# A change to a kernel

A Trainium2 kernel in raw Bass. Each change is traced through the code before it is run; then its result is given, and at the end why.

## The inputs

From the reference program:

~~~python
kernel_name = 'mk_decoder_preln_d1_seqx_r8_245d09'
~~~

The reference program's inputs, by name, type and shape:

~~~text
x: float32 [8, 256, 128]
ctx_1024: float32 [8, 512, 128]
mask_Bx1xSxS2_bf1: bool [8, 1, 256, 512]
L0_attn_Wq: float32 [128, 128]
L0_attn_Wk: float32 [128, 128]
L0_attn_Wv: float32 [128, 128]
L0_attn_Wo: float32 [128, 128]
L0_xattn_Wq: float32 [128, 128]
L0_xattn_bq: float32 [128]
L0_xattn_Wk: float32 [128, 128]
L0_xattn_bk: float32 [128]
L0_xattn_Wv: float32 [128, 128]
L0_xattn_bv: float32 [128]
L0_xattn_Wo: float32 [128, 128]
L0_xattn_bo: float32 [128]
L0_ffn_keys: float32 [16, 128]
L0_ffn_w1: float32 [16, 512, 128]
L0_ffn_b1: float32 [16, 512]
L0_ffn_w2: float32 [16, 128, 512]
L0_ffn_b2: float32 [16, 128]
L0_ffn_rw: float32 [16, 128]
L0_ffn_rb: float32 [16]
~~~

## The kernel

This version passes the check below. Parts that the changes do not touch are left out, as marked.

~~~python
from contextlib import ExitStack
import numpy as np
import concourse.bass as bass
from concourse import mybir
F32 = mybir.dt.float32
F32R = mybir.dt.float32r
BF16 = mybir.dt.bfloat16
U8 = mybir.dt.uint8
ALU = mybir.AluOpType
ACT = mybir.ActivationFunctionType
AX = mybir.AxisListType.X
P = 128
B, N, D = 8, 256, 128
M = 512
H, HD = 16, 8
TN, TM = N // P, M // P
NT = B * TN
R, G = 4, H // 4
GP = G // 2
E, TOPK, FF = 16, 4, 512
FC = FF // P
CAP = B * N
SLOTS = 256
# ... lines 24 to 31 left out
def wait(eng, sem, value, apart=None):
# ... lines 33 to 36 left out
class Chain:
    def __init__(self, eng, sem, apart=None):
        self.apart = apart
        self.eng, self.sem, self.base, self.n, self.loop0, self.per = eng, sem, 0, 0, None, None
# ... lines 41 to 45 left out
    def link(self, ins):
        self.step(ins)
        self.sync()
# ... lines 49 to 57 left out
def decoder_block(nc, a, out):
    with ExitStack() as ctx:
        def sb(name, shape, dt=F32):
            return ctx.enter_context(nc.sbuf_tensor(name, shape, dt))
        def sem(name):
            return ctx.enter_context(nc.semaphore(name))
        X = sb("X", [P, NT, D])
# ... lines 65 to 69 left out
        bn_mv = sb("bn_mv", [P, NT, 2])
        ln_sd = sb("ln_sd", [P, NT])
        ln_rs = sb("ln_rs", [P, NT])
        ln_t = sb("ln_t", [P, NT])
# ... lines 74 to 95 left out
        ln_var, ln_dev, xn_rdy = sem("ln_var"), sem("ln_dev"), sem("xn_rdy")
# ... lines 97 to 108 left out
        def ln_vector(dve, ch):
# ... lines 110 to 120 left out
            for t in range(NT):
                dve.tensor_scalar(XN[:, t, :], X[:, t, :], bn_mv[:, t, 0:1], ln_rs[:, t:t + 1],
                                  ALU.subtract, ALU.mult).then_inc(xn_rdy, 1)
        def ln_scalar(act):
            act.wait_ge(ln_var, 1)
            act.activation(ln_sd[:, :], bn_mv[:, :, 1], ACT.Sqrt, bias=eps_c[:, 0:1]).then_inc(ln_dev, 1)
        def ln_tensor(pe):
            for t in range(NT):
                pe.wait_ge(xn_rdy, t + 1)
# ... lines 130 to 141 left out
        at = [0]
# ... lines 143 to 147 left out
        XN = over_Y([NT, D], "t d", t=NT)
# ... lines 149 to 152 left out
        A0 = over_Y([NT, 2 * H], "t h", t=NT)
        A1 = over_Y([NT, 2 * H], "t h", t=NT)
        A2 = over_Y([NT, 2 * H], "t h", t=NT)
        VF = sS("VF", [NT, H, VW])
# ... lines 157 to 160 left out
        UQT, UKT = sS("UQT", [2, G, N], F32R), sS("UKT", [2, G, N], F32R)
        HIk, LOk = sS("HIk", [NT, D], F32R), sS("LOk", [NT, D])
        NF = sS("NF", [NT, 2 * H, 2])
        QG, KG = sS("QG", [NT, H, 5]), sS("KG", [NT, H, 5])
        UQ, UK = sS("UQ", [TN, H, 32], F32R), sS("UK", [TN, H, 32], F32R)
        GQ, GK = sS("GQ", [TN, H, 8], F32R), sS("GK", [TN, 4 * (H * 8 + 8)], F32R)
# ... lines 167 to 175 left out
        def d_count(n):
            return sum(m % H in EVAC for m in range(n + 1))
# ... lines 178 to 182 left out
        WR = 8
        W = sB("W", [WR, TM, N])
        OTX = sB("OT", [2, 2, N])
        QFT2 = sB("QFT2", [G, N], F32R)
        MBT = sB("MBT", [2, TM, N], BF16)
        keysT, rwT, rb_b = sB("keysT", [E]), sB("rwT", [E]), sB("rb", [E])
        kw, ksq, lc = sB("kw", [E]), sB("ksq", [E]), sB("lc", [E])
# ... lines 190 to 210 left out
        PAST, PASTN, MAPF, MAPI = sB("PAST", [E]), sB("PASTN", [E]), sB("MAPF", [4]), sB("MAPI", [2], I32)
# ... lines 212 to 215 left out
        topX, sX = sub_arena("X")
        XNx = sX("XN", [NT, D])
        QX = XNx
        xnTx = sX("xnT", [NT * P])
        QFT = sX("QFT", [G, N], F32R)
        junk = sX("junk", [TN, M], BF16)
        MX = sX("MX", [TN, H])
# ... lines 223 to 226 left out
        QF, KF = sX("QF", [TN, H, 32], F32R), sX("KF", [TM, H, 32], F32R)
        VX = sX("VX", [2, TM, H, VW])
# ... lines 229 to 231 left out
        KFT = sX("KFT", [2, G, M], F32R)
        topX.close()
        ve2_rdy, lnv2_rdy, r2_rdy, hl_rdy, bo_rdy = (sem("ve2_rdy"), sem("lnv2_rdy"), sem("r2_rdy"), sem("hl_rdy"),
                                                     sem("bo_rdy"))
        wx_in, x_const = sem("wx_in"), sem("x_const")
        c_in, m_in, mt_in = ([sem(f"{n}_in{i}") for i in range(2)] for n in ("c", "m", "mt"))
        t_full, t_act, t_dve = sem("t_full"), sem("t_act"), sem("t_dve")
# ... lines 239 to 241 left out
        mx_full = [sem(f"mx_full{i}") for i in range(4)]
        mx_rdy, e_full, e_rdy = sem("mx_rdy"), sem("e_full"), sem("e_rdy")
# ... lines 244 to 246 left out
        W2_EARLY = 8
# ... lines 248 to 255 left out
        ZT = W[:, :, :, :].rearrange("p a b c -> p (a b c)").rearrange("p (q j t d) -> p q j t d", q=NT // 4, j=TOPK, t=4)
        topF.close()
        topB.close()
        TB = NT // 4
# ... lines 260 to 274 left out
        z_in = [sem(f"z_in{i}") for i in range(TB)]
        z_sum, out_done = sem("z_sum"), sem("out_done")
        HS = H
        E_BANKS = (slot[0], slot[1])
# ... lines 279 to 297 stand in the diff
            return 2 * (hs // 2 ^ 1), hs % 2
        MAX_BANKS = 2
# ... lines 300 to 309 stand in the diff
        def t_count(i):
            on_dve = on_vector(T_ORDER[i][0])
            return (t_dve if on_dve else t_act), sum(on_vector(x) == on_dve for x, _ in T_ORDER[:i + 1])
        def t_emptied(*x):
            return t_count(T_AT[x])
        def t_bank(*x):
            return BANKS[T_ORDER[T_AT[x]][1]]
        def t_before(*x):
            same = [i for i in range(T_AT[x]) if T_ORDER[i][1] == T_ORDER[T_AT[x]][1]]
            return t_count(same[-1]) if same else (t_act, 0)
        def normal_rows(eng, c):
# ... lines 321 to 323 left out
            for tt in range(TN):
                t = TN * c + tt
                eng.tensor_scalar(ROW[:, p, tt, :, 0:D], X[:, t, :].unsqueeze(1).broadcast_to([P, TOPK, D]),
                                  bn_mv[:, t, 0:1], RSTD[:, tt:tt + 1], ALU.subtract, ALU.mult).then_inc(row_rdy, 1)
# ... lines 328 to 331 left out
        def _(sp):
            x_t = a["x"].rearrange("b (t p) d -> p (b t) d", p=P)
            for q in range(4):
                sp.dma_start(X[:, 4 * q:4 * q + 4, :], x_t[:, 4 * q:4 * q + 4, :]).then_inc(x_in, 16)
            for j, n in enumerate(WEIGHTS[:3]):
                sp.dma_start(wqkv[:, j * D:(j + 1) * D], a[n]).then_inc(w_in, 16)
            sp.dma_start(wo_s[:, :], a["woT_s"]).then_inc(w_in, 16)
            sp.wait_ge(blank_rdy, 1)
            for e in range(E + 1):
                sp.dma_start(rows[e * CAP:(e + 1) * CAP, :].rearrange("(n p i) c -> p n (i c)", p=P, i=2),
                             blank[:, :, :].rearrange("p i c -> p (i c)").unsqueeze(1)
                             .broadcast_to([P, CAP // SLOTS, 2 * RW])).then_inc(fill_done, 16)
            sp.wait_ge(s_tfull, B * STI)
            sp.dma_start(wq_x[:, :], a["wqT_x"]).then_inc(wx_in, 16)
            sp.dma_start(wkv_x[:, 0:D], a["wkT_x"]).then_inc(wx_in, 16)
            sp.dma_start(wkv_x[:, D:2 * D], a["wvT_x"]).then_inc(wx_in, 16)
            sp.dma_start(wo_x[:, :], a["woT_x"]).then_inc(wx_in, 16)
            for dst, n in ((bq_x[:, :], "bq_x"), (bkv_x[:, 0:D], "bk_x"), (bkv_x[:, D:2 * D], "bv_x"),
                           (bo_x[:, :], "bo_x")):
                sp.dma_start(dst, a[n].partition_broadcast(P)).then_inc(wx_in, 16)
            m_t = a["mask"].rearrange("b (t p) m -> b p t m", p=P)
            mT_t = a["maskT"].rearrange("b (t p) q -> b p t q", p=P)
            for c in range(2):
                sp.dma_start(CT[:, c], a["ctxT"][c]).then_inc(c_in[c], 16)
                sp.dma_start(M8[:, c], m_t[c]).then_inc(m_in[c], 16)
                sp.dma_start(MT8[:, c], mT_t[c]).then_inc(mt_in[c], 16)
            sp.wait_ge(s_done, B)
            sp.wait_ge(fill_done, 16 * (E + 1))
            for dst, src in ((keysT[:, :], a["keysT"]), (rwT[:, :], a["rwT"]), (rb_b[:, :], a["rb"].partition_broadcast(P)),
                             (B1[:], a["b1"])):
                sp.dma_start(dst, src).then_inc(rw_in, 16)
            w2_t = a["w2T"].rearrange("e (c p) d -> e p c d", p=P)
# ... lines 364 to 370 stand in the diff
                    sp.wait_ge(t_full, T_AT["kv1", c - 2] + 1)
                    sp.dma_start(CT[:, p], a["ctxT"][c]).then_inc(c_in[p], 16)
                    sp.wait_ge(mb_rdy, c - 1)
                    sp.dma_start(M8[:, p], m_t[c]).then_inc(m_in[p], 16)
                    sp.wait_ge(mbt_rdy, c - 1)
                    sp.dma_start(MT8[:, p], mT_t[c]).then_inc(mt_in[p], 16)
# ... lines 377 to 384 stand in the diff
            sp.wait_ge(pv_done, R * G * B)
            sp.dma_start(B2B[:, :], a["b2"].rearrange("e d -> (e d)").partition_broadcast(P)).then_inc(b2_in, 16)
            sp.wait_ge(map_rdy, 1)
            for s in sent:
                sp.wait_ge(s, 16 * TN * TOPK * (B // 2))
            for t in range(TILES):
                s = t % NR
                wait(sp, rout[s], 32 * (t // NR))
                at = sp.value_load(MAPI[t:t + 1, 1:2], min_val=0, max_val=(E + 1) * CAP - SLOTS)
                sp.dma_start(RIN[:, s], rows[bass.ds(at, SLOTS), :].rearrange("(p i) c -> p i c", i=2)).then_inc(rin[s], 16)
            for s in range(NR):
                sp.wait_ge(rout[s], 32 * len(range(s, TILES, NR)))
            for q in range(TB):
                for j in (0, 2):
                    sp.dma_start(ZT[:, q, j], picks[j * CAP + q * 512:j * CAP + q * 512 + 512, :]
                                 .rearrange("(t p) d -> p t d", p=P)).then_inc(z_in[q], 16)
            o_t = out.rearrange("b (t p) d -> p (b t) d", p=P)
            for q in range(TB):
                sp.wait_ge(z_sum, q + 1)
                sp.dma_start(o_t[:, 4 * q:4 * q + 4, :], X[:, 4 * q:4 * q + 4, :]).then_inc(out_done, 16)
            sp.wait_ge(out_done, 16 * TB)
        @block.gpsimd
        def _(g):
            ch = Chain(g, pool_step, apart_g)
            ch.step(g.memset(eps_c[:, :], EPS))
            ch.link(g.memset(blank[:, :, :], 0.0))
            ch.link(g.memset(blank[:, :, D:D + 1], float(1 << 22)))
            g.sem_inc(blank_rdy, 1)
            ch.link(g.memset(ident[:, :], 0.0))
            ch.link(g.affine_select(out=ident[:, :], in_=ident[:, :], compare_op=ALU.not_equal, fill=1.0,
# ... lines 415 to 429 left out
            def features(b):
# ... lines 431 to 438 left out
                g.tensor_copy(UK[:, :, :, 26:28], NF[:, bt, H:2 * H, :]).then_inc(s_feat, 1)
                transposed("GK")
                for tt in range(TN):
                    g.tensor_copy(GK[:, tt].rearrange("p (v x) -> p v x", v=4)[:, :, 0:H * 8]
# ... lines 443 to 447 left out
                g.tensor_copy(UQ[:, :, :, 24:26], NF[:, bt, 0:H, :]).then_inc(s_feat, 1)
                transposed("GQ")
                g.tensor_copy(GQ[:, :, :, 0:5], QG[:, bt]).then_inc(s_feat, 1)
            def add_root(k):
                g.wait_ge(root_rdy, k + 1)
                for n in range(R * k, R * k + R):
                    g.tensor_tensor(Y[:, n % YR], Y[:, n % YR], Zr[:, n % ZR], ALU.add).then_inc(f_rdy, 1)
            def heads(x):
                return x.rearrange("p t (h d) -> p t h d", d=HD)
            def values(c):
                wait(g, pv_done, R * G * (c - 1))
                g.wait_ge(*t_emptied("kv1", c))
                g.tensor_copy(VX[:, c % 2, :, :, 0:8], heads(VST[:, :, :])).then_inc(vx_rdy, 1)
            def q_features(c, half):
                if c:
                    g.wait_ge(t_full, T_AT[("s0", "s1")[half], c - 1] + 1)
                cols, hs = slice(64 * half, 64 * half + 64), slice(8 * half, 8 * half + 8)
                g.wait_ge(hl_rdy, 2 * (c // 2) + 2)
# ... lines 466 to 470 left out
            def k_features(c):
                if c:
                    g.wait_ge(t_full, T_AT["k3", c - 1] + 1)
                g.wait_ge(k_rdy, c * 2 + 2)
                g.tensor_copy(KF[:, :, :, 0:8], heads(KV[:, :, :])).then_inc(kf_rdy, 1)
                g.wait_ge(kf_rdy, c * 3 + 1)
                g.tensor_copy(KF[:, :, :, 16:24], KF[:, :, :, 0:8]).then_inc(kf_rdy, 1)
                g.tensor_tensor(KF[:, :, :, 8:16], heads(KV[:, :, :]), KF[:].bitcast(F32)[:, :, :, 0:8],
                                ALU.subtract).then_inc(kf_rdy, 1)
            g.wait_ge(hi_rdy, 3)
            g.tensor_tensor(LOq[:], QKV[:, :, 0:D], HQ, ALU.subtract).then_inc(lo_rdy, 1)
# ... lines 482 to 484 left out
            for b in range(B + 1):
                if b:
                    add_root(G * b - G)
                if b + 1 < B:
                    features(b + 1)
                if b == B - 1:
# ... lines 491 to 493 left out
                    ch.sync()
                    ch.step(g.memset(KF[:].bitcast(F32)[:, :, :, 24:26], 1.0))
                    for p in range(2):
                        ch.step(g.memset(VX[:, p, :, :, 8:9], 1.0))
# ... lines 498 to 513 stand in the diff
            g.wait_ge(fill_done, 16 * (E + 1))
            ch.step(g.memset(ones[:, :], 1.0))
            ch.step(g.memset(ones_bf[:, :], 1.0))
            ch.link(g.memset(tri_bf[:, :], 1.0))
            ch.step(g.affine_select(out=tri_bf[:, :], in_=tri_bf[:, :], compare_op=ALU.is_gt, fill=0.0,
# ... lines 519 to 522 left out
            ch.step(g.iota(PAD[:], pattern=[[SLOTS, TILES], [1, 2]], base=TOPK * CAP, channel_multiplier=2))
            ch.link(g.iota(part_i[:, :], pattern=[[0, 1]], base=0, channel_multiplier=1))
            for dst, src in ((iota_f, iota_i), (step_f, step_i), (first_f, first_i), (part_f, part_i), (NEXT, first_i)):
                ch.step(g.tensor_copy(dst[:, :], src[:, :]))
            ch.step(g.tensor_copy(PAD_F[:], PAD[:]))
# ... lines 528 to 534 stand in the diff
                g.iota(AT_I[:], pattern=[[P, TN], [CAP, TOPK]], base=c * N, channel_multiplier=1).then_inc(at_rdy, 1)
                g.wait_ge(at_rdy, c + 1)
                g.tensor_copy(ROW[:, p, :, :, D], AT_I[:]).then_inc(row_id, 1)
                g.wait_ge(row_id, c + 1)
# ... lines 539 to 548 left out
            for b in range(B):
                if b + 1 < B:
                    q_features(b + 1, 1)
                if b >= 3:
                    send(b - 3, 1)
                if b + 1 < B:
                    values(b + 1)
# ... lines 556 to 561 stand in the diff
                if b:
                    normal_rows(g, b - 1)
            send(B - 3, 1)
            for c in (B - 2, B - 1):
# ... lines 566 to 576 left out
        def _(act):
# ... lines 578 to 580 left out
            for t in range(0, NT, 2):
# ... lines 582 to 591 left out
            def item_copy(b, n):
# ... lines 593 to 596 left out
                if n == 0:
                    wait(act, y_rdy, H * (b - 1))
# ... lines 599 to 605 left out
            def evacuate(b, h):
                if not 0 <= b < B:
                    return
                n = b * H + h
# ... lines 610 to 612 left out
            def root(b, g):
                if not 0 <= b < B:
                    return
                k = G * b + g
# ... lines 617 to 619 left out
            def log(b, g):
                if not 0 <= b < B:
                    return
                k = G * b + g
# ... lines 624 to 626 left out
            def exponential(b, g):
                if not 0 <= b < B:
                    return
                k = G * b + g
# ... lines 631 to 633 left out
            def out_copy(b, q):
                if not 0 <= b < B:
                    return
                act.wait_ge(pv_full, R * (G * b + 2 * q + 2))
                wait(act, turn_full, 2 * b + q)
                act.copy(OT[:, :, :], ops[:, :, :]).then_inc(o_rdy, 1)
            def t_copy(n, c):
                src = t_bank(n, c)
                act.wait_ge(t_full, T_AT[n, c] + 1)
                if n == "nx":
                    ins = act.copy(xnTx[:, 512 * c:512 * c + 512], src)
                elif n == "n3":
                    ins = act.copy(XT3[:, :], src[:, 0:TN * P])
                elif n[0] == "k":
# ... lines 648 to 653 left out
            def weights_x(b, hs):
# ... lines 655 to 657 left out
                wait(act, pv_done, R * (b * G + u // 2 - 1))
                at = 2 * u % WR
                act.activation(W[:, at:at + 2, 2 * j:2 * j + 2, :].rearrange("p h t n -> p h (t n)"),
                               E_BANKS[k % 2][:, :, :], ACT.Exp, scale=SCALE).then_inc(e_rdy, 1)
            def out_copy_x(b, q):
                act.wait_ge(pv_done, R * (b * G + 2 * q + 2))
                if b:
                    act.wait_ge(t_full, T_AT[("turn0", "turn1")[q], b - 1] + 1)
# ... lines 666 to 679 left out
            def inverse_root_x(k):
                v = slice(*PARTS[k])
                act.wait_ge(ve2_rdy, k + 1)
                act.activation(ln_rs[:, v], ln_sd[:, v], ACT.Ln).then_inc(lnv2_rdy, 1)
                act.wait_ge(lnv2_rdy, k + 1)
                act.activation(ln_rs[:, v], ln_rs[:, v], ACT.Exp, scale=-0.5).then_inc(r2_rdy, 1)
            for b in range(-2, B + 1):
# ... lines 687 to 693 left out
                if b == B:
                    t_copy("q0", 0)
                    t_copy("q1", 0)
# ... lines 697 to 709 left out
                if b == B - 1:
                    inverse_root_x(0)
# ... lines 712 to 717 left out
                if 0 <= b < B - 1:
                    act.preload_act_table_set("sqrt_and_others")
                root(b + 1, 0)
                item_copy(b + 2, 3)
# ... lines 722 to 728 stand in the diff
            for b in range(B):
                here = t_loop(b)
                for hs in range(HS):
                    weights_x(b, hs)
                    if b and hs == 3:
                        out_copy_x(b - 1, 1)
                    if hs == 11:
                        out_copy_x(b, 0)
                    if b + 1 < B and hs == 2:
# ... lines 738 to 743 stand in the diff
                        if at == hs and not on_vector((n, c)):
                            t_copy(n, c)
            t_copy("n3", B - 2)
            out_copy_x(B - 1, 1)
# ... lines 748 to 772 left out
            at = stage_high(0)
            x_high(0)
            for t in range(TILES):
# ... lines 776 to 778 left out
                gelus(t, at)
                at = after
            for s in range(NR):
                act.wait_ge(rout[s], 32 * len(range(s, TILES, NR)))
            for q in range(TB):
# ... lines 784 to 787 left out
        def _(pe):
# ... lines 789 to 791 left out
            for t in range(NT):
# ... lines 793 to 797 left out
            pe.wait_ge(qkv_even, NT // 2)
            pe.wait_ge(qkv_odd, NT // 2)
            def s_item(b, n):
# ... lines 801 to 808 left out
                elif what[0] == "G":
                    parts = [(j, tt, GK[:, tt, (int(what[2]) + j) * H * 8:(int(what[2]) + j + 1) * H * 8])
# ... lines 811 to 818 left out
            def scores(b, h):
                n, p = b * H + h, b % 2
# ... lines 821 to 833 left out
            def product(b, g):
                if not 0 <= b < B:
                    return
                k = b * G + g
# ... lines 838 to 843 left out
                for kt in range(TN):
                    for r in range(R):
                        h = R * g + r
                        ins = pe.matmul(ops[32 * r:32 * r + VW, g % 2, :], VF[:, TN * b + kt, h, :],
                                        Y[:, (b * H + h) % YR, kt * N:(kt + 1) * N], start=(kt == 0), stop=(kt == TN - 1))
# ... lines 849 to 874 left out
                                    start=True, stop=True)
                ins.then_inc(pj_full, 1)
            def item(n, c):
                p, dst = c % 2, t_bank(n, c)
# ... lines 879 to 885 stand in the diff
                    for t in range(4):
                        ins = pe.matmul(dst[:, t * P:(t + 1) * P], xnTx[:, (4 * c + t) * P:(4 * c + t + 1) * P],
                                        wq_x[:, :], start=True, stop=True)
                elif n in ("kv0", "kv1"):
# ... lines 890 to 894 left out
                elif n in ("k0", "k1", "k2", "k3"):
# ... lines 896 to 900 left out
                elif n in ("q0", "q1", "s0", "s1"):
# ... lines 902 to 911 left out
                elif n == "ks":
# ... lines 913 to 915 left out
                elif n == "n3":
# ... lines 917 to 919 left out
                elif n in ("turn0", "turn1"):
# ... lines 921 to 926 left out
                elif n == "lg":
                    pe.wait_ge(*t_emptied("n3", c))
# ... lines 929 to 932 left out
                elif n == "tr":
# ... lines 934 to 946 left out
                ins.then_inc(t_full, 1)
            KEYS_AT = (((0,), (1,), (2,), (3,)), ((), (0, 1), (2,), (3,)))
            def maxima(c, hs):
                h0, t = pair(hs)
                n = c * HS + hs
                if hs % 4 == 0:
                    pe.wait_ge(*t_emptied(f"k{hs // 4}", c))
                if hs % 8 == 0:
                    pe.wait_ge(*t_emptied(f"q{hs // 8}", c))
                for i in range(2):
                    h = h0 + i
                    g, r = h // R, slice(32 * (h % R), 32 * (h % R) + 24)
                    wait(pe, mx_rdy, 2 * n + i + (1 - 2 * MAX_BANKS if c == 0 else -1))
                    pe.matmul(max_bank(c, hs, i)[0], QFT[r, g, t * P:(t + 1) * P], KFT[r, c % 2, g, :],
                              start=True, stop=True).then_inc(max_bank(c, hs, i)[1], 1)
            def scores_x(b, hs):
                u, j = hs // 2, hs % 2
                k, g, p = b * HS + hs, u // 2, b % 2
                E = E_BANKS[k % 2]
                if hs == 0:
                    pe.wait_ge(mbt_rdy, b + 1)
                if hs % 8 == 0:
                    pe.wait_ge(*t_emptied(f"s{hs // 8}", b))
# ... lines 970 to 983 left out
            def product_x(b, g, t):
                k = b * G + g
# ... lines 986 to 1000 left out
            for b in range(B):
                product(b - 2, 2)
                product(b - 2, 3)
                for h in range(H):
# ... lines 1005 to 1011 left out
                    for n in ITEMS_AFTER.get(h, ()):
                        s_item(b + 1, n)
                    if b == B - 1 and h in (6, 7):
# ... lines 1015 to 1017 left out
                        item(("kv0", "kv1")[h - 6], 0)
# ... lines 1019 to 1027 left out
            item("k0", 0)
            item("k1", 0)
            product(z, 0)
            turn(z - 1, 1)
            item("k2", 0)
            item("k3", 0)
            turn_back(z - 1)
# ... lines 1035 to 1048 stand in the diff
            pe.wait_ge(*t_emptied("pq", 0))
            pe.wait_ge(*t_emptied("q1", 0))
            for hs in range(HS):
                maxima(0, hs)
# ... lines 1053 to 1055 left out
                    turn_back(z)
                if hs == 6:
                    project(z)
                for ((n, c), _), at in zip(T_NEXT, T_NEXT_AT):
# ... lines 1060 to 1067 stand in the diff
                for hs in range(HS):
                    scores_x(b, hs)
                    for t in KEYS_AT[hs // 4 % 2][hs % 4]:
                        if hs >= 4:
                            product_x(b, hs // 4 - 1, t)
                        elif b:
                            product_x(b - 1, G - 1, t)
                    for (n, c), at in here:
                        if at == hs:
                            item(n, c)
            for t in range(TM):
                product_x(B - 1, G - 1, t)
            for n, c in T_TAIL:
                item(n, c)
# ... lines 1082 to 1110 left out
            pe.wait_ge(mx_rdy, 2 * H * B)
            pe.wait_ge(e_rdy, HS * B)
            pe.wait_ge(*t_emptied("tr", B))
# ... lines 1114 to 1126 left out
        def _(dve):
# ... lines 1128 to 1138 left out
            for t in range(1, NT, 2):
# ... lines 1140 to 1146 left out
            ch.step(dve.tensor_scalar(A0, NRM, -1.0, 1.0, ALU.mult, ALU.add))
            dve.wait_ge(hi_rdy, 2)
            ch.step(dve.scalar_tensor_tensor(out=LOk[:], in0=K, scalar=-2.0, in1=HIk[:].bitcast(F32),
                                             op0=ALU.mult, op1=ALU.subtract))
            ch.sync()
            ch.step(dve.tensor_tensor(NF[:, :, :, 1], NRM, NF[:, :, :, 0], ALU.subtract))
            ch.link(dve.tensor_scalar(A1, A0, 0.0, None, ALU.is_equal))
            ch.link(dve.tensor_tensor(A2, A0, A1, ALU.add))
            ch.step(dve.tensor_scalar(A1, A1, -1.0, 1.0, ALU.mult, ALU.add))
            ch.link(dve.reciprocal(NRM, A2))
            ch.link(dve.tensor_tensor(A1, A1, NRM, ALU.mult))
            qa, ka = slice(0, H), slice(H, 2 * H)
# ... lines 1159 to 1161 left out
            ch.step(dve.tensor_scalar(KG[:].bitcast(F32R)[:, :, :, 0], A1[:, :, ka], 2.0, None, ALU.mult))
            ch.step(dve.tensor_scalar(KG[:, :, :, 3], A0[:, :, ka], 0.0, BIG, ALU.is_le, ALU.mult))
            ch.step(dve.tensor_scalar(KG[:, :, :, 4], A0[:, :, ka], 0.0, BIG, ALU.is_ge, ALU.mult))
            ch.sync()
            ch.step(dve.tensor_copy(QG[:, :, :, 1], QG[:, :, :, 0]))
            ch.step(dve.tensor_tensor(QG[:, :, :, 2], A1[:, :, qa], QG[:, :, :, 0], ALU.subtract))
            ch.step(dve.scalar_tensor_tensor(out=KG[:, :, :, 1], in0=A1[:, :, ka], scalar=2.0, in1=KG[:, :, :, 0],
                                             op0=ALU.mult, op1=ALU.subtract))
# ... lines 1170 to 1172 left out
            def s_back_at(b, k):
                if not 0 <= b < B:
                    return
                if k == 0:
# ... lines 1177 to 1180 left out
                    dve.tensor_tensor(On[:].rearrange("p t (h d) -> p (t h) d", d=HD), o[:, :, 0:8],
                                      rec[:].rearrange("p t h -> p (t h)").unsqueeze(2).broadcast_to([P, TN * H, HD]),
                                      ALU.mult).then_inc(on_rdy, 1)
                elif k == 1:
                    dve.wait_ge(tr_full, b + 1)
                    dve.tensor_copy(OnT[:, :], bps[:, 0:N]).then_inc(ont_rdy, 1)
                else:
                    dve.wait_ge(pj_full, b + 1)
                    xb = X[:, bass.ts(b, TN), :]
# ... lines 1190 to 1201 left out
            def excess_of(n):
                if n % R == 0:
                    wait(dve, pv_full, n - YR + R)
                if n % H in EVAC:
                    dve.wait_ge(*u_count(n))
                    dve.wait_ge(d_rdy, d_count(n))
                    dve.scalar_tensor_tensor(out=Y[:, n % YR], in0=slot[n % 2][:, 1, :], scalar=2.0 / DENOM_MIN,
                                             in1=FB[:, n % FR], op0=ALU.min, op1=ALU.mult).then_inc(y_rdy, 1)
                else:
                    dve.wait_ge(g_rdy, g_count(n))
                    dve.scalar_tensor_tensor(out=Y[:, n % YR], in0=slot[n % 2][:, 0, :], scalar=0.0,
                                             in1=FB[:, n % FR], op0=ALU.max, op1=ALU.mult).then_inc(y_rdy, 1)
            def square(b, h):
# ... lines 1215 to 1220 left out
                dve.scalar_tensor_tensor(out=Zr[:, n % ZR:n % ZR + 2, :], in0=v, scalar=2.0, in1=v,
                                         op0=ALU.add, op1=ALU.mult).then_inc(z_rdy, 1)
            def keys_values(name, c):
                n = int(name[2])
                dve.wait_ge(t_full, T_AT[name, c] + 1)
# ... lines 1226 to 1231 left out
                dve.tensor_tensor(VST[:, 2 * n:2 * n + 2, :], src[:, :, D:2 * D],
                                  bkv_x[:, D:2 * D].unsqueeze(1).broadcast_to([P, 2, D]), ALU.add).then_inc(t_dve, 1)
            def mask_q(c):
                dve.wait_ge(m_in[c % 2], 16 * (c // 2 + 1))
                dve.tensor_scalar(MB[:, c % 2], M8[:, c % 2], 1.0, BIG, ALU.subtract, ALU.mult).then_inc(mb_rdy, 1)
            def maximum(c, hs):
# ... lines 1238 to 1241 left out
                for i in range(2):
                    wait(dve, mx_rdy, 2 * n + i - 1)
                    bank, full, count = max_bank(c, hs, i)
                    dve.wait_ge(full, count)
                    dve.tensor_tensor_reduce(out=junk[:, i, :], in0=bank, in1=MB[:, c % 2, t, :], scale=1.0,
                                             scalar=-3.0e38, op0=ALU.add, op1=ALU.max,
                                             accum_out=MX[:, t, h0 + i:h0 + i + 1]).then_inc(mx_rdy, 1)
            def shift(c, half):
                hs = slice(8 * half, 8 * half + 8)
                dve.wait_ge(mx_rdy, c * (2 * H) + H * (half + 1))
                dve.wait_ge(t_full, T_AT[("q0", "q1")[half], c] + 1)
                dve.tensor_scalar(QF[:, :, hs, 24], MX[:, :, hs], -1.0, None,
                                  ALU.mult).then_inc(qmax_rdy, 1)
                dve.wait_ge(qmax_rdy, c * 2 + half + 1)
                dve.scalar_tensor_tensor(out=QF[:, :, hs, 25], in0=MX[:, :, hs], scalar=-1.0, in1=QF[:].bitcast(F32)[:, :, hs, 24],
                                         op0=ALU.mult, op1=ALU.subtract).then_inc(q2_rdy, 1)
            rch = Chain(dve, rt_step)
            def stats(c):
                dve.wait_ge(*t_emptied("proj", c))
                for t in range(TN * c, TN * c + TN):
                    rch.step(dve.bn_stats(bn_st[:, t, :], X[:, t, :]))
                rch.sync()
                for t in range(TN * c, TN * c + TN):
                    rch.step(dve.bn_aggr(bn_mv[:, t, :], bn_st[:, t, :]))
                rch.sync()
                dve.tensor_scalar(VE[:, :], bn_mv[:, TN * c:TN * c + TN, 1], EPS, None, ALU.add).then_inc(ve_rdy, 1)
            def refine(c):
                dve.wait_ge(r0_rdy, c + 1)
                wait(dve, row_rdy, TN * c)
                rch.link(dve.tensor_tensor(RT_[:, :], R0[:, :], R0[:, :], ALU.mult))
                rch.link(dve.tensor_tensor(RT_[:, :], RT_[:, :], VE[:, :], ALU.mult))
                rch.link(dve.tensor_scalar(RT_[:, :], RT_[:, :], -0.5, 1.5, ALU.mult, ALU.add))
                dve.tensor_tensor(RSTD[:, :], R0[:, :], RT_[:, :], ALU.mult).then_inc(rs_rdy, 1)
            def choose(c):
                if c == 0:
                    dve.wait_ge(rt_const, 1)
                dve.wait_ge(t_full, T_AT["lg", c] + 1)
                dve.tensor_tensor(LG[:], t_bank("lg", c)[:, 0:TN * E].rearrange("p (t e) -> p t e", e=E),
                                  lc[:, :].unsqueeze(1).broadcast_to([P, TN, E]), ALU.add).then_inc(t_dve, 1)
                dve.wait_ge(*t_emptied("lg", c))
# ... lines 1282 to 1286 left out
                dve.tensor_tensor(D4[:], TOP[:, :, 0:TOPK], TOP[:, :, 0:1].broadcast_to([P, TN, TOPK]),
                                  ALU.subtract).then_inc(d4_rdy, 1)
                rch.sync()
            def chosen(c):
                rch.link(dve.tensor_copy(TOPF[:], TOPI[:]))
# ... lines 1292 to 1299 left out
            def weigh(c):
                dve.wait_ge(x4_rdy, c + 1)
                rch.link(dve.tensor_reduce(SM[:, :], EX4[:, :, :], AX, ALU.add))
                rch.link(dve.reciprocal(RS[:, :], SM[:, :]))
                dve.tensor_tensor(ROW[:, c % 2, :, :, D + 1], EX4[:, :, :], RS[:, :].unsqueeze(2).broadcast_to([P, TN, TOPK]),
                                  ALU.mult).then_inc(wgt_rdy, 1)
            def place(c):
                rch.link(dve.tensor_tensor(POSB[:], bps[:, N:N + TN * E].rearrange("p (t e) -> p t e", e=E),
                                           NEXT[:, :].unsqueeze(1).broadcast_to([P, TN, E]), ALU.add))
                dve.tensor_tensor(NEXT[:, :], bps[:, N + TN * E:N + TN * E + E], NEXT[:, :], ALU.add).then_inc(t_dve, 1)
                for tt in range(TN):
                    rch.step(dve.tensor_tensor(POSQ[:, tt], EQ[:, tt], POSB[:, tt].unsqueeze(1).broadcast_to([P, TOPK, E]),
                                               ALU.mult))
                rch.sync()
                rch.link(dve.tensor_reduce(POSF[:, :, :].rearrange("p t j -> p (t j)"),
# ... lines 1315 to 1317 left out
            def tile_map():
                dve.wait_ge(*t_emptied("tr", B))
                rch.step(dve.tensor_tensor(LOW[:], iota_f[:, :].unsqueeze(2).broadcast_to([P, E, E]),
                                           iota_f[:, :].unsqueeze(1).broadcast_to([P, E, E]), ALU.is_ge))
                rch.link(dve.tensor_tensor(CNT[:, :], NEXT[:, :], first_f[:, :], ALU.subtract))
                rch.link(dve.tensor_tensor(CMP[:], CNT[:, :].unsqueeze(2).broadcast_to([P, E, 8]),
                                           step_f[:, :].unsqueeze(1).broadcast_to([P, E, 8]), ALU.is_gt))
                rch.link(dve.tensor_reduce(TILE_N[:, :], CMP[:], AX, ALU.add))
                rch.link(dve.tensor_tensor(LOWN[:], LOW[:], TILE_N[:, :].unsqueeze(1).broadcast_to([P, E, E]), ALU.mult))
                rch.link(dve.tensor_reduce(END[:, :], LOWN[:], AX, ALU.add))
                rch.link(dve.tensor_scalar(PAST[:, :], END[:, :], part_f[:, 0:1], None, ALU.is_le))
                rch.step(dve.tensor_tensor(PASTN[:, :], PAST[:, :], TILE_N[:, :], ALU.mult))
                rch.link(dve.tensor_reduce(MAPF[:, 3:4], PAST[:, :], AX, ALU.add))
                rch.step(dve.tensor_scalar(MAPF[:, 0:1], MAPF[:, 3:4], float(E - 1), None, ALU.min))
                rch.link(dve.tensor_reduce(MAPF[:, 1:2], PASTN[:, :], AX, ALU.add))
                rch.link(dve.tensor_tensor(MAPF[:, 2:3], part_f[:, :], MAPF[:, 1:2], ALU.subtract))
                rch.link(dve.tensor_scalar(MAPF[:, 2:3], MAPF[:, 2:3], float(CAP // SLOTS - 1), float(SLOTS), ALU.min, ALU.mult))
                rch.link(dve.scalar_tensor_tensor(out=MAPF[:, 1:2], in0=MAPF[:, 3:4], scalar=float(CAP),
                                                  in1=MAPF[:, 2:3], op0=ALU.mult, op1=ALU.add))
                dve.tensor_copy(MAPI[:, :], MAPF[:, 0:2]).then_inc(map_rdy, 1)
            def back_at(n, b):
                dve.wait_ge(t_full, T_AT[n, b] + 1)
                if n in ("turn0", "turn1"):
                    q = int(n[4])
                    o = t_bank(n, b).rearrange("p (t h x) -> p t h x", t=TN, x=32)
# ... lines 1343 to 1345 left out
                    dve.tensor_tensor(On[:, :, 64 * q:64 * q + 64].rearrange("p t (h d) -> p t h d", d=HD), o[:, :, :, 0:8],
                                      rq.unsqueeze(3).broadcast_to([P, TN, H // 2, HD]), ALU.mult).then_inc(t_dve, 1)
                elif n == "tr":
                    if b < B:
                        i = dve.tensor_copy(OnT[:, :], bps[:, 0:N])
                        if b == 0:
                            i.then_inc(t_dve, 1)
                    if b:
                        place(b - 1)
                else:
                    xb = X[:, bass.ts(b, TN), :]
                    if b == 0:
                        dve.wait_ge(bo_rdy, len(PARTS))
                    dve.tensor_tensor(xb, bps[:, 0:N].rearrange("p (t d) -> p t d", t=TN), xb,
                                      ALU.add).then_inc(t_dve, 1)
            def stats_x(k):
                lo, hi = PARTS[k]
                dve.wait_ge(s_done, hi // TN)
                for t in range(lo, hi):
                    ch.step(dve.bn_stats(bn_st[:, t, :], X[:, t, :]))
                ch.sync()
                for t in range(lo, hi):
                    ch.step(dve.bn_aggr(bn_mv[:, t, :], bn_st[:, t, :]))
                ch.sync()
                dve.tensor_scalar(ln_sd[:, lo:hi], bn_mv[:, lo:hi, 1], EPS, None, ALU.add).then_inc(ve2_rdy, 1)
            def normal_x(k):
                v = slice(*PARTS[k])
                dve.wait_ge(r2_rdy, k + 1)
# ... lines 1374 to 1381 stand in the diff
                dve.wait_ge(t_full, T_AT["nx", q] + 1)
                dve.tensor_copy(xnTx[:, 512 * q:512 * q + 512], t_bank("nx", q)).then_inc(t_dve, 1)
            def query(q):
                v = slice(4 * q, 4 * q + 4)
                dve.wait_ge(t_full, T_AT["pq", q] + 1)
                dve.tensor_tensor(QX[:, v, :], t_bank("pq", q).rearrange("p (t d) -> p t d", d=D),
                                  bq_x[:, :].unsqueeze(1).broadcast_to([P, 4, D]), ALU.add).then_inc(t_dve, 1)
                dve.wait_ge(*t_emptied("pq", q))
                dve.wait_ge(s_feat, B * FEATS)
                dve.tensor_copy(HIq[:, v], QX[:, v, :]).then_inc(hl_rdy, 1)
                dve.wait_ge(hl_rdy, 2 * q + 1)
                dve.tensor_tensor(LOq[:, v], QX[:, v, :], HIq[:, v].bitcast(F32), ALU.subtract).then_inc(hl_rdy, 1)
            def first_features():
                dve.wait_ge(x_const, 1)
                dve.wait_ge(hl_rdy, 2)
                for f, src, n in ((0, HIq[:, 0:TN].bitcast(F32), 1), (8, HIq[:, 0:TN].bitcast(F32), 1), (16, LOq[:, 0:TN], 10)):
                    dve.tensor_copy(QF[:, :, :, f:f + 8], src.rearrange("p t (h d) -> p t h d", d=HD)).then_inc(qf_rdy, n)
            def first_keys(j):
                dve.wait_ge(t_full, T_AT[f"k{j}", 0] + 1)
                dve.tensor_copy(KFT[:, 0, j, :], t_bank(f"k{j}", 0)).then_inc(t_dve, 1)
# ... lines 1402 to 1438 left out
            stats_x(0)
            first_keys(0)
            first_keys(1)
            s_back_at(B - 2, 0)
            first_keys(2)
            first_keys(3)
            mask_q(0)
# ... lines 1446 to 1461 stand in the diff
                if h == 4:
                    keys_values("kv1", 1)
                if h == 5:
                    s_back_at(B - 1, 1)
# ... lines 1466 to 1486 stand in the diff
                for hs in range(HS):
                    if b + 1 < B:
                        maximum(b + 1, hs)
                        if hs in (7, 15):
# ... lines 1491 to 1493 left out
                    for (n, c), at in here:
                        if at == hs and n in ("kv0", "kv1"):
                            keys_values(n, c)
                        elif at == hs and n in ("turn0", "turn1", "tr", "proj"):
# ... lines 1498 to 1503 stand in the diff
                        weigh(b - 2)
                    if b and hs == 12:
                        stats(b - 1)
                    if b and hs == 14:
# ... lines 1508 to 1523 left out
            def stage_low(t):
                e = dve.value_load(MAPI[t:t + 1, 0:1], min_val=0, max_val=E - 1)
                dve.wait_ge(w1_high, t + 1)
                dve.tensor_tensor(W1l[:, t % 2, :], W1[:, bass.ds(e * FF, FF)], W1h[:, t % 2, :].bitcast(F32),
                                  ALU.subtract).then_inc(w1_low, 1)
                return e
            def x_low(t):
                dve.wait_ge(x_hi, t + 1)
                dve.tensor_tensor(xTl[:, t % 2, :], tps[t % 2][:, 0:SLOTS], xTh[:, t % 2, :].bitcast(F32),
                                  ALU.subtract).then_inc(x_lo, 1)
            def weigh_out(t, e):
# ... lines 1535 to 1542 left out
                dve.tensor_tensor(ROUT[:, s], ROUT[:, s], RIN[:, s, :, D + 1:D + 2].broadcast_to([P, 2, D]),
                                  ALU.mult).then_inc(y_rdy2, 1)
            dve.wait_ge(map_rdy, 1)
            dve.wait_ge(pv_done, R * G * B)
            dve.wait_ge(b2_in, 16)
            at = []
            for t in range(2):
                x_low(t)
                at.append(stage_low(t))
            for t in range(TILES):
                if t + 2 < TILES:
                    x_low(t + 2)
                    at.append(stage_low(t + 2))
                weigh_out(t, at[t])
            for q in range(TB):
                dve.wait_ge(z_in[q], 16 * TOPK)
                xq = X[:, 4 * q:4 * q + 4, :]
                for j in range(TOPK):
                    i = dve.tensor_tensor(xq, ZT[:, q, j], xq, ALU.add)
                    if j < TOPK - 1:
                        rch.link(i)
# ... lines 1564 to 1589 left out
~~~

## The check

Each version is built for the chip and then run in the instruction-level simulator with its race detector on. The run must end, and the outputs must be finite and agree with the reference within bounds. A version can fail by a data race, a semaphore race, a deadlock, NaN or inf, wrong values, a read of memory that it has not written, or a refusal by the build. The simulator fills memory that was never written with NaN and refuses most reads of bytes that still belong to an earlier tile.

## Change 1, to the kernel above

~~~diff
--- before.py
+++ after.py
@@ -279,19 +279,20 @@
         BANKS = {"t": bps[:, :], "m0": tps[0][:, :], "m1": tps[1][:, :], "e0": slot[0][:, 0, :],
                  "e1": slot[0][:, 1, :], "e2": slot[1][:, 0, :], "e3": slot[1][:, 1, :]}
         PARTS = ((0, 12), (12, 16))
+        ns_rdy, xg_rdy = sem("ns_rdy"), sem("xg_rdy")
         T_FIRST = ((("kv0", 0), "m0"), (("kv1", 0), "m1"), (("k0", 0), "m0"), (("k1", 0), "m1"), (("k2", 0), "m0"),
-                   (("k3", 0), "m1"), (("nx", 0), "e0"), (("nx", 1), "e1"), (("nx", 2), "m0"), (("pq", 0), "m1"),
-                   (("pq", 1), "e2"), (("pq", 2), "e3"), (("q0", 0), "e0"), (("q1", 0), "e1"))
+                   (("k3", 0), "m1"), (("nx", 0), "e0"), (("pq", 0), "e1"), (("q0", 0), "e2"), (("q1", 0), "e3"))
         T_NEXT = ((("kv0", 1), "e2"), (("kv1", 1), "e3"), (("k0", 1), "e2"), (("k1", 1), "e3"), (("s0", 0), "e2"),
-                  (("nx", 3), "e3"), (("k2", 1), "e2"), (("pq", 3), "e3"), (("q0", 1), "e2"), (("ks", 0), "e3"))
-        T_NEXT_AT = (2, 3, 7, 8, 9, 11, 12, 13, 14, 14)
+                  (("k2", 1), "e3"), (("q0", 1), "e2"))
+        T_NEXT_AT = (2, 3, 8, 9, 10, 12, 13)
+        T_EXTRA = {0: (("nx", 1, 2), ("pq", 1, 4), ("ks", 0, 7), ("nx", 2, 9), ("pq", 2, 11)), 1: (("nx", 3, 2), ("pq", 3, 4))}
         T_LOOP = (("s1", 0, 0), ("k3", 1, 1), ("n3", -2, 2), ("turn0", -1, 3), ("lg", -2, 4), ("q1", 1, 5),
                   ("kv0", 2, 6), ("turn1", -1, 7), ("kv1", 2, 8), ("tr", -1, 9), ("s0", 1, 10), ("proj", -1, 11),
                   ("k0", 2, 12), ("k1", 2, 13), ("q0", 2, 14), ("k2", 2, 15))
         T_TAIL = (("turn0", B - 1), ("n3", B - 2), ("lg", B - 2), ("turn1", B - 1), ("tr", B - 1), ("proj", B - 1),
                   ("n3", B - 1), ("lg", B - 1), ("tr", B))
         DVE_KINDS = ("kv0", "kv1", "turn0", "turn1", "lg", "tr", "proj", "ks", "pq")
-        DVE_ITEMS = (("k0", 0), ("k1", 0), ("k2", 0), ("k3", 0), ("nx", 0), ("nx", 1), ("nx", 2))
+        DVE_ITEMS = (("k0", 0), ("k1", 0), ("k2", 0), ("k3", 0), ("nx", 0))
         def on_vector(x):
             return x[0] in DVE_KINDS or x in DVE_ITEMS
         def pair(hs):
@@ -300,10 +301,11 @@
         def max_bank(c, hs, i):
             if c == 0:
                 j = hs % MAX_BANKS
-                return BANKS[("m", "e")[j] + str(i)], mx_full[2 * j + i], hs // MAX_BANKS + 1
+                return BANKS[("e", "m")[j] + str(i)], mx_full[2 * j + i], hs // MAX_BANKS + 1
             return BANKS["m" + str(i)], mx_full[i], HS // MAX_BANKS + (c - 1) * HS + hs + 1
         def t_loop(b):
-            return [((n, b + d), hs) for n, d, hs in T_LOOP if 0 <= b + d < B]
+            own = [((n, b + d), hs) for n, d, hs in T_LOOP if 0 <= b + d < B]
+            return sorted(own + [((n, c), hs) for n, c, hs in T_EXTRA.get(b, ())], key=lambda x: x[1])
         T_ORDER = (list(T_FIRST) + list(T_NEXT) + [(x, "t") for b in range(B) for x, _ in t_loop(b)]
                    + [(x, "t") for x in T_TAIL])
         T_AT = {x: i for i, (x, _) in enumerate(T_ORDER)}
@@ -364,7 +366,6 @@
             def load_w2(e):
                 sp.dma_start(W2[:, e * FC * D:(e + 1) * FC * D].rearrange("p (c d) -> p c d", c=FC), w2_t[e]
                              ).then_inc(w2_in, 16)
-            sp.wait_ge(hl_rdy, 2 * TB)
             for c in range(1, B):
                 p = c % 2
                 if c >= 2:
@@ -377,8 +378,11 @@
                 if c < 5:
                     for e in range(4 * c - 4, 4 * c):
                         sp.dma_start(W1[:, e * FF:(e + 1) * FF], a["w1T"][e]).then_inc(w1_in, 16)
-                        if e < W2_EARLY:
-                            load_w2(e)
+                if c in (3, 4):
+                    if c == 3:
+                        sp.wait_ge(hl_rdy, 2 * TB)
+                    for e in range(4 * c - 12, 4 * c - 8):
+                        load_w2(e)
             sp.wait_ge(*t_emptied("proj", B - 1))
             for e in range(W2_EARLY, E):
                 load_w2(e)
@@ -498,16 +502,26 @@
                     ch.sync()
                     g.sem_inc(x_const, 1)
                 if b:
-                    for k in (1, 2, 3):
-                        add_root(G * b - G + k)
-                if b == B - 1:
-                    k_features(0)
+                    add_root(G * b - G + 1)
+                    if b == B:
+                        k_features(0)
+                    add_root(G * b - G + 2)
+                    add_root(G * b - G + 3)
             def add_bias(k):
                 lo, hi = PARTS[k]
-                g.wait_ge(xn_rdy, NT + hi)
+                if k == 0:
+                    g.wait_ge(xn_rdy, NT + 4)
+                g.wait_ge(xg_rdy, hi - 4)
                 g.tensor_tensor(X[:, lo:hi, :], X[:, lo:hi, :], bo_x[:, :].unsqueeze(1).broadcast_to([P, hi - lo, D]),
                                 ALU.add).then_inc(bo_rdy, 1)
+            def normal_rest(k):
+                lo, hi = PARTS[k]
+                g.wait_ge(ns_rdy, k + 1)
+                for t in range(max(lo, 4), hi):
+                    g.tensor_scalar(XNx[:, t, :], X[:, t, :], bn_mv[:, t, 0:1], ln_rs[:, t:t + 1],
+                                    ALU.subtract, ALU.mult).then_inc(xg_rdy, 1)
             values(0)
+            normal_rest(0)
             add_bias(0)
             k_features(1)
             g.wait_ge(s_done, B)
@@ -528,7 +542,6 @@
             ch.sync()
             g.sem_inc(rt_const, 1)
             q_features(1, 0)
-            add_bias(1)
             def send_ready(c):
                 p = c % 2
                 wait(g, sent[p], 16 * TN * TOPK * (c // 2))
@@ -556,6 +569,9 @@
                 if b + 2 < B:
                     k_features(b + 2)
                     q_features(b + 2, 0)
+                if b == 0:
+                    normal_rest(1)
+                    add_bias(1)
                 if b >= 2:
                     send_ready(b - 2)
                     send(b - 2, 0)
@@ -722,7 +738,6 @@
                 out_copy(b, 0)
             act.wait_ge(s_done, B)
             mask_k(0)
-            inverse_root_x(1)
             for (n, c), _ in T_NEXT:
                 if not on_vector((n, c)):
                     t_copy(n, c)
@@ -738,6 +753,8 @@
                         mask_k(b + 1)
                     if b >= 2 and hs == 6:
                         pick_weights(b - 2)
+                    if b == 0 and hs == 8:
+                        inverse_root_x(1)
                     if b and hs == 13:
                         inverse_root(b - 1)
                     for (n, c), at in here:
@@ -879,7 +896,10 @@
                 wait(pe, *t_before(n, c))
                 if n == "nx":
                     for t in range(4):
-                        pe.wait_ge(xn_rdy, NT + 4 * c + t + 1)
+                        if c:
+                            pe.wait_ge(xg_rdy, 4 * (c - 1) + t + 1)
+                        else:
+                            pe.wait_ge(xn_rdy, NT + t + 1)
                         ins = pe.transpose(dst[:, t * P:(t + 1) * P], XNx[:, 4 * c + t, :], ident[:, :])
                 elif n == "pq":
                     pe.wait_ge(*t_emptied("nx", c))
@@ -1035,14 +1055,10 @@
             product(z, 1)
             pe.wait_ge(y_rdy, B * H)
             item("nx", 0)
-            item("nx", 1)
             project(z - 1)
-            item("nx", 2)
             item("pq", 0)
             turn(z, 0)
             product(z, 2)
-            item("pq", 1)
-            item("pq", 2)
             item("q0", 0)
             item("q1", 0)
             product(z, 3)
@@ -1060,8 +1076,8 @@
                     if at == hs:
                         item(n, c)
             pe.wait_ge(*t_emptied("q0", 1))
-            pe.wait_ge(*t_emptied("ks", 0))
-            pe.wait_ge(mx_rdy, 2 * H)
+            pe.wait_ge(*t_emptied("k2", 1))
+            pe.wait_ge(mx_rdy, 2 * (H - 1))
             pe.wait_ge(s_done, B)
             for b in range(B):
                 here = t_loop(b)
@@ -1374,8 +1390,11 @@
                 ch.link(dve.tensor_tensor(ln_t[:, v], ln_rs[:, v], ln_rs[:, v], ALU.mult))
                 ch.link(dve.tensor_tensor(ln_t[:, v], ln_t[:, v], ln_sd[:, v], ALU.mult))
                 ch.link(dve.tensor_scalar(ln_t[:, v], ln_t[:, v], -0.5, 1.5, ALU.mult, ALU.add))
-                ch.link(dve.tensor_tensor(ln_rs[:, v], ln_rs[:, v], ln_t[:, v], ALU.mult))
-                for t in range(*PARTS[k]):
+                dve.tensor_tensor(ln_rs[:, v], ln_rs[:, v], ln_t[:, v], ALU.mult).then_inc(ns_rdy, 1)
+                if k:
+                    return
+                dve.wait_ge(ns_rdy, 1)
+                for t in range(4):
                     dve.tensor_scalar(XNx[:, t, :], X[:, t, :], bn_mv[:, t, 0:1], ln_rs[:, t:t + 1],
                                       ALU.subtract, ALU.mult).then_inc(xn_rdy, 1)
             def turned_x(q):
@@ -1446,16 +1465,12 @@
             normal_x(0)
             s_back_at(B - 2, 1)
             turned_x(0)
-            turned_x(1)
             s_back_at(B - 2, 2)
-            turned_x(2)
             query(0)
             first_features()
             dve.wait_ge(f_rdy, B * H)
             for h in range(H):
                 maximum(0, h)
-                if h in (0, 1):
-                    query(h + 1)
                 if h == 3:
                     s_back_at(B - 1, 0)
                     keys_values("kv0", 1)
@@ -1466,21 +1481,12 @@
                 if h == 7:
                     s_back_at(B - 1, 2)
                     shift(0, 0)
-                if h == 8:
-                    stats_x(1)
-                if h == 10:
-                    normal_x(1)
                 if h == 12:
                     mask_q(1)
                     dve.wait_ge(rw_in, 16 * 4)
                     dve.scalar_tensor_tensor(out=kw[:, :], in0=keysT[:, :], scalar=2.0, in1=rwT[:, :],
                                              op0=ALU.mult, op1=ALU.add).then_inc(kw_rdy, 1)
                     dve.tensor_tensor(ksq[:, :], keysT[:, :], keysT[:, :], ALU.mult).then_inc(kw_rdy, 1)
-                if h == 14:
-                    query(3)
-                if h == 15:
-                    dve.wait_ge(t_full, T_AT["ks", 0] + 1)
-                    dve.tensor_tensor(lc[:, :], rb_b[:, :], t_bank("ks", 0)[:, 0:E], ALU.subtract).then_inc(t_dve, 1)
             shift(0, 1)
             for b in range(B):
                 here = t_loop(b)
@@ -1498,6 +1504,15 @@
                             back_at(n, c)
                         elif at == hs and n == "lg":
                             choose(c)
+                        elif at == hs and n == "pq":
+                            query(c)
+                        elif at == hs and n == "ks":
+                            dve.wait_ge(t_full, T_AT["ks", 0] + 1)
+                            dve.tensor_tensor(lc[:, :], rb_b[:, :], t_bank("ks", 0)[:, 0:E], ALU.subtract).then_inc(t_dve, 1)
+                    if b == 0 and hs == 5:
+                        stats_x(1)
+                    if b == 0 and hs == 10:
+                        normal_x(1)
                     if b >= 2 and hs == 5:
                         chosen(b - 2)
                     if b >= 2 and hs == 10:
~~~

### Trace

1. Hunks, in order.
 - Tables: adds semaphores `ns_rdy` and `xg_rdy`. T_FIRST shrinks to 10 items and T_NEXT to 7. T_EXTRA puts nx1, pq1, ks, nx2, pq2 (b=0) and nx3, pq3 (b=1) in bank "t". nx1 and nx2 leave DVE_ITEMS.
 - `max_bank` at c=0 swaps to e first, then m. `t_loop` merges and sorts the extras.
 - SP: the `hl_rdy` wait moves from before the c loop to c=3; W2 loads 0..7 move to c=3,4; W1 loads stay.
 - Pool: `k_features(0)` moves to b=B; `normal_rest` is new; `add_bias` waits change; part 1 moves into loop b=0.
 - ACT: `inverse_root_x(1)` moves to b=0, hs=8.
 - PE: nx waits, item order and pre-loop waits change.
 - DVE: `normal_x` keeps t=0..3; queries, ks and part 1 move into the loop.

2. Does PE issue order still equal T_ORDER? First part: kv0, kv1, k0..k3, nx0, pq0, q0, q1, which matches. T_NEXT runs through `zip(T_NEXT, T_NEXT_AT)`, 7 with 7. b=0 sorted: s1(0)@0, k3(1)@1, nx1@2, pq1@4, q1(1)@5, kv0(2)@6, ks@7, kv1(2)@8, nx2@9, s0(1)@10, pq2@11, k0@12, k1@13, q0@14, k2@15. PE, ACT and DVE scan the same `here`. All keys of T_AT are unique.

3. Do `t_dve` and `t_act` follow that order? DVE issues first_keys 0..3, `turned_x(0)`, `query(0)`, kv0(1), kv1(1), then pq1, kv0(2), ks, kv1(2), pq2. That is the table's order, one increment each. nx1..nx3 are off the vector list, so `t_copy` takes the "nx" branch in the ACT loop. T_NEXT on ACT is k0, k1, s0, k2, q0(1). Counts agree.

4. Bank reuse before the maxima. hs=0 at c=0 writes e0 and e1, last held by nx0 and pq0. `pe.wait_ge(*t_emptied("pq", 0))` covers pq0; pq0 itself waited for nx0. hs=1 writes m0 and m1, last k2(0), k3(0); both precede pq0 in the `t_dve` count. The `2*hs+i-3` wait matches reuse after two steps: hs=2, i=0 needs 1. At c=1, hs=0, bank m0 was used last at hs=15, whose first maximum brings mx_rdy to 31; the wait is 2*16-1=31, and 32 for m1.

5. `mx_full` at c=0: index 2j+i, eight increments each. For c=1, `HS // MAX_BANKS + hs + 1` = 9 at hs=0 on mx_full[0], which holds 8 from the e banks. Correct, though bank and semaphore no longer share a name.

6. `scores_x(0,0)` writes slot[0], last used by maxima hs=14: mx_rdy 30 is exactly `2 * (H - 1)`. `scores_x(0,1)` writes slot[1]; its last users are q0(1) on e2 and k2(1) on e3, and both are waited for. Earlier e2/e3 users go through `t_before`, starting at q0(0), q1(0). Bank "t" starts with s1(0) after `s_done` B; each extra then follows its predecessor's evacuation. A whole bank holds nx or pq: 4*128 fp32 = 512 columns.

7. Pool's new writes. `normal_rest(0)` waits ns_rdy 1, then t=4..11 gives xg_rdy 8; part 1 gives 12. nx1 waits 1..4, nx2 5..8, nx3 9..12; nx0 still waits NT+1..NT+4, which DVE raises. The form of `tensor_scalar` equals that of `normal_rows(g, ...)`, all in SBUF, so it is legal. On DVE the last write of ln_rs carries ns_rdy, and `dve.wait_ge(ns_rdy, 1)` guards its scalar read; the Trainium skill's VectorE page states that a same-engine read of a fresh scalar is stale without one.

8. Could `add_bias` overwrite X too early? Part 0 waits xn_rdy NT+4 (DVE readers t=0..3) and xg_rdy 8 (its own rows). The statistics precede ns_rdy. Part 1 waits 12. `stats_x(1)` read X[12:16] after s_done 8. proj(0) on DVE waits bo_rdy 2 before touching X. Later `stats(2)` rewrites bn_mv[4:6]; nx on PE waited xg_rdy, and DVE waited t_full of pq. `query(1)` overwrites XNx[4:8] only after pq1, hence after nx1. No race there.

9. Cycle through part 1? DVE hs=5 raises ve2_rdy 2; ACT at hs=8 answers; DVE waits at hs=10. ACT reaches hs=8 with scores up to 8. Maxima in the loop can need DVE through hs=7 by then, which it can finish. Pool at b=0: q_features(1,1) needs s1(0)@0; k_features(2) needs kv1(2)@8; q_features(2,0) needs s0(1)@10 and hl_rdy 4 from query(1)@4. Then `normal_rest(1)` needs DVE hs=10. nx3 at b=1 hs=2 and bo_rdy 2 at b=1 hs=11 are reachable. q0(2)@14 comes after s0(1). q_features(4) wants 6 and q_features(6) wants 8, both raised by b=1.

10. `k_features(0)` now waits behind add_root of (B-1, 0) and (B-1, 1), while PE stands at `item("k0", 0)`. Does root(z,1) need PE work after k0? `out_copy(z,0)` needs product(z,1), which needs that root, so the root must come before it on ACT. Scores of z are issued in the loop before k0. product(z-1,3) and turn(z-1,0) should also precede it, since product(z,0) and turn(z-1,1) follow; those lines are left out. No cycle appears in the printed part. KV overwrites by kv0(1) sit behind left-out waits.

11. ks: kw and ksq come at h=12 of the first maxima loop, long before ks@7 of b=0; lc is first read by `choose(0)` at b=2. kv1 and s0 in T_NEXT: s0(0)@10 follows `shift(0,0)` at h=7; q0(1)@13 follows q_features(1,0), whose s_done B comes at h=7.

12. SP. CT, M8 and MT8 reloads have their own waits (t_full of kv1(c-2), mb_rdy, mbt_rdy), so the lost `hl_rdy` wait does not expose them. The CT load for c=3 precedes the new wait; hl_rdy 8 comes at b=1 hs=4, and CT for c=4 is wanted only in b=2. No deadlock. W2: e=0..3 and 4..7, total 8, same order.

13. W1 for e=0..11 is now written with no hl_rdy wait, while XNx, xnTx and HIq are still in use. Does W1 lie over XNx or xnTx? Its allocation is left out. Readers of HIq outlast even the old wait, so W1 cannot lie over HIq. XNx and xnTx are 8 KiB each, 16 KiB together, the same as eight W2 experts, which fits W2 alone needing the wait that was kept. This stays open; no printed line shows an overlap.

14. Weighing: bank, semaphore and order counts all close. The riskiest new accesses are the W1 loads after only s_done and fill_done, with no printed line that closes them; among the visible ones it is Pool's XNx rows, closed by `pe.wait_ge(xg_rdy, 4 * (c - 1) + t + 1)`. The forecast is a pass; a race on W1 would be the likeliest failure.

Verdict before the run: it passes the check (chance of passing: 73 in 100).

### Result

The version passed the check. It also gave the right result on a Trainium2 chip.

## Why change 1 passed

A near version failed with a data race:

~~~text
RaceCondition: Single-core race (core 0)
WRITE(X) without proper synchronization with prior op READ(X) which is Pool instruction #251, but this WRITE is only synchronized with Pool instructions through #241.
Prior Instruction I-1225 :  PL TensorScalarPtr wait:S[ns_rdy]>=1 out=[dt.float32@X_XN_set+512:[[2048, 128], [1, 128]]] in=[dt.float32@X_set+512:[[2048, 128], [1, 128]], dt.float32@bn_mv_set+8:[[32, 128], [1, 1]], dt.float32@ln_rs_set+4:[[16, 128], [1, 1]]] op0=AluOpType.subtract reverse0=False op1=AluOpType.mult reverse1=False apply_transpose=False is_tensor_scalar_addr=False is_scalar_tensor_tensor=False is_tensor_tensor_scan=False negate_second_output=False  update:S[xg_rdy]++1
[cut]
~~~

From that version to this one:

~~~diff
--- before.py
+++ after.py
@@ -367,5 +367,4 @@
                 sp.dma_start(W2[:, e * FC * D:(e + 1) * FC * D].rearrange("p (c d) -> p c d", c=FC), w2_t[e]
                              ).then_inc(w2_in, 16)
-            sp.wait_ge(hl_rdy, 2 * TB)
             for c in range(1, B):
                 p = c % 2
@@ -380,6 +379,9 @@
                     for e in range(4 * c - 4, 4 * c):
                         sp.dma_start(W1[:, e * FF:(e + 1) * FF], a["w1T"][e]).then_inc(w1_in, 16)
-                        if e < W2_EARLY:
-                            load_w2(e)
+                if c in (3, 4):
+                    if c == 3:
+                        sp.wait_ge(hl_rdy, 2 * TB)
+                    for e in range(4 * c - 12, 4 * c - 8):
+                        load_w2(e)
             sp.wait_ge(*t_emptied("proj", B - 1))
             for e in range(W2_EARLY, E):
@@ -510,4 +512,5 @@
                 if k == 0:
                     g.wait_ge(xn_rdy, NT + 4)
+                g.wait_ge(xg_rdy, hi - 4)
                 g.tensor_tensor(X[:, lo:hi, :], X[:, lo:hi, :], bo_x[:, :].unsqueeze(1).broadcast_to([P, hi - lo, D]),
                                 ALU.add).then_inc(bo_rdy, 1)
~~~

The riskiest point is `add_bias`, which rewrites X in place straight after Pool's new row normalisation has read it. `normal_rest(0)` reads X[:, 4..11] and raises `xg_rdy` eight times. `add_bias(0)` writes X[:, 0:12] and waits xn_rdy NT + 4 for DVE's four rows, and `g.wait_ge(xg_rdy, hi - 4)`, which is 8, for Pool's own. Part 1 waits 12, after rows 12..15.

The near version lacks exactly that line. Its message names the prior read: offsets X+512, bn_mv+8 and ln_rs+4 all give t=4, the first Pool row (#251), while the write is synchronised with Pool only through #241. The writer is not named; it is likely `add_bias(0)`. The deciding rule comes from the message: Pool program order alone does not order a later write behind an earlier Pool read.

The GPSIMD page describes a hazard between different cores. Here both operands start at the same partition and cover all 128, so each core rewrites what it read itself. Harm from the near version on a chip is not run. Before the change all these readers were on DVE, and `g.wait_ge(xn_rdy, NT + hi)` covered them.

The other differing lines, the SP `hl_rdy` wait and the W2 loads, do not touch this pair.

The trace in hindsight. The forecast was right. Step 8 decided it: xn_rdy NT+4 plus xg_rdy 8 and 12 cover every reader of X before `add_bias`. Step 14 is false in "after only s_done and fill_done": that fits c=1, but the loads for c=2 and c=3 also follow the `t_full`, `mb_rdy` and `mbt_rdy` waits. Step 14 ranked W1 and the XNx rows as riskiest, while the near version broke on X itself. Step 13's doubt rested on a left-out allocation; the simulator found no race there, and the chip result was right. Step 10's order of Pool roots against `item("k0", 0)` rested on left-out lines; the run ended, so no cycle exists.

To carry over. When work that reads a buffer moves onto the engine that later overwrites it in place, check that a wait or an explicit drain puts the overwrite behind the moved reads, even on one Pool queue, and that the old wait was split to cover both engines' readers.
